# A change to a kernel

A Trainium2 kernel in Tile. Each change is traced through the code before it is run; then its result is given, and at the end why.

## The inputs

From the reference program:

~~~python
kernel_name = 'mk_adj_preln_d2_adj_512_76e627'
~~~

The reference program's inputs, by name, type and shape:

~~~text
x: float32 [4096, 512]
adj: float32 [4096, 4096]
L0_gnn_W: float32 [512, 512]
L1_gnn_weight: float32 [512, 512]
L1_gnn_bias: float32 [512]
L1_gnn_node_w: float32 [512, 1]
L1_gnn_edge_w: float32 [512, 512]
~~~

## The kernel

This version passes the check below. Parts that the changes do not touch are left out, as marked.

~~~python
# ... lines 1 to 5 stand in the diff
from concourse._compat import with_exitstack
from concourse.masks import make_identity
F32 = mybir.dt.float32
BF16 = mybir.dt.bfloat16
U32 = mybir.dt.uint32
I32 = mybir.dt.int32
AF = mybir.ActivationFunctionType
# ... lines 13 to 16 left out
P = 128
EPS = 1e-10
CLIP = 1.0 - 1e-7
LN_EPS = 1e-5
NEG_BIG = -9000000000000000.0
SEGMENTS = [0, 16, 8, 8, 7, 6, 6, 5] + [5] * 8 + [4] * 8 + [3] * 8
ROW_SLOTS = [0, 20, 14, 12, 11, 9, 9, 8, 8, 8, 6, 7, 6, 5, 5, 6, 5, 5, 5, 5, 5, 4, 5, 4] + [4] * 8
ROW_SUMS = 2
REST = 16
LIST_CAPS = (64, 24, 24, 24)
Z_MIN, Z_MAX = 1e-20, 1e30
# ... lines 28 to 33 stand in the diff
class RowMath:
    def __init__(self, nc, pool):
        self.nc, self.pool = nc, pool
    def tile(self, tag, T):
        W = T if T < 2 else -(-T // 8) * 8
        return self.pool.tile([P, W], F32, tag=f"{tag}{W}", name=tag)[:, :T]
# ... lines 40 to 85 left out
    def mul(self, a, b, T, tag="ml"):
# ... lines 87 to 89 left out
    def recip(self, a, T, tag="rc"):
# ... lines 91 to 106 left out
):
    nc = tc.nc
    N, D = x.shape
    NT = N // P
    DC = D // P
    T4 = 4
# ... lines 113 to 119 left out
    LAG = 2
    const = ctx.enter_context(tc.tile_pool(name="const", bufs=1))
# ... lines 122 to 127 left out
    def bank(tag, bufs):
        return psum.tile([P, CB], F32, tag=tag, name=tag, bufs=bufs)
# ... lines 130 to 169 left out
    with tc.tile_pool(name="ab", bufs=1) as ab:
        Y = [ab.tile([P, T2, D], F32, tag=f"Y{g}", name=f"Y{g}") for g in range(NT // T2)]
        G = [ab.tile([P, T2, 2], F32, tag=f"G{g}", name=f"G{g}") for g in range(NT // T2)]
        for g in range(NT // T2):
            xs = x_sb[g * T2 // T4][:, g * T2 % T4 : g * T2 % T4 + T2, :]
# ... lines 175 to 217 left out
        edge_sb = load_weight("w0", edge_w)
        weight_sb = load_weight("w1", weight)
        for g in range(NT // T2):
# ... lines 221 to 248 left out
            tm = ab.tile([P, T2, D], F32, tag="tm", name="tm", bufs=2)
# ... lines 250 to 278 left out
            xs = x_sb[g * T2 // T4][:, g * T2 % T4 : g * T2 % T4 + T2, :]
# ... lines 280 to 293 left out
            a = cd.tile([P, AB], F32, tag="adj", name="adj", bufs=6)
            nc.sync.dma_start(a, adj[r * P : (r + 1) * P, b * AB : (b + 1) * AB])
            adj_sb[r].append(a)
    with tc.tile_pool(name="c", bufs=1) as cp:
# ... lines 298 to 332 left out
        nc.scalar.activation(nexp, logit, AF.Exp, bias=ngm, accum_out=ls)
# ... lines 334 to 338 left out
    dp = ctx.enter_context(tc.tile_pool(name="d", bufs=1))
    bias_sb = dp.tile([P, D], F32, tag="bias", name="bias")
    nc.sync.dma_start(bias_sb, bias.partition_broadcast(P))
    e_sb, neg_max, zsum, acc, x1 = {}, {}, {}, {}, {}
# ... lines 343 to 349 left out
        ps = bank("mm", 4)
# ... lines 351 to 372 left out
    def attend(r, k):
        if k == 0:
            acc[r] = bank("sm", 2)
            x1[r] = dp.tile([P, D], F32, tag="x1", name="x1", bufs=2)
# ... lines 377 to 403 left out
    for r in range(NT):
# ... lines 405 to 407 left out
        for k in range(NCB + LAG):
            if r + 1 < NT and k < NCB:
                scores(r + 1, k)
            if k >= LAG:
                attend(r, k - LAG)
        finish(r)
@with_exitstack
def listed_path(
    ctx: ExitStack,
# ... lines 417 to 422 left out
    weight: bass.AP,
    bias: bass.AP,
# ... lines 425 to 427 left out
):
    nc = tc.nc
    N, D = x.shape
    NT = N // P
    DC = D // P
    T4 = 4
    T8 = 8
    NK = NT // T8
# ... lines 436 to 438 left out
    NS = ROW_SLOTS
    L1 = P // T8
    L2 = 2
    K2 = P // L2
    NW = N - P
    const = ctx.enter_context(tc.tile_pool(name="const", bufs=1))
    res = ctx.enter_context(tc.tile_pool(name="res", bufs=1))
    small = ctx.enter_context(tc.tile_pool(name="small", bufs=3))
    psum = ctx.enter_context(tc.tile_pool(name="psum", bufs=1, space=PSUM))
    dram = ctx.enter_context(tc.tile_pool(name="dram", bufs=1, space=DRAM))
    all_banks = [psum.tile([P, CB], F32, tag=f"bank{i}", name=f"bank{i}") for i in range(8)]
    dealt = {}
    def deal(**uses):
        for use, which in uses.items():
# ... lines 453 to 459 stand in the diff
    def rsqrt(v, T, plus=0.0, low=None):
        w = row_scalars("rs_w", T)
        if low is None:
# ... lines 463 to 468 left out
        nc.vector.tensor_scalar(guess, half, -1.0, float(0x5F3759DF), ALU.mult, ALU.add)
        y = guess.bitcast(F32)
        for _ in range(3):
# ... lines 472 to 487 left out
    ends_of = {n: segment_ends(n, P, N) for n in sorted(set(SEGMENTS)) if n}
    starts = const.tile([P, 8 * sum(ends_of)], F32, tag="starts", name="starts")
    start_of, o = {}, 0
    for n, ends in ends_of.items():
        for i, c in enumerate([P] + ends[:-1]):
            nc.gpsimd.memset(starts[:, o + 8 * i : o + 8 * i + 8], float(P * (N - c)))
# ... lines 494 to 499 left out
    nc.vector.tensor_scalar(past, row_col, 1.0 / P, float(N), ALU.mult, ALU.add)
# ... lines 501 to 508 left out
    share = const.tile([P, K2], F32, tag="share", name="share")
    nc.vector.tensor_reduce(share, ident.rearrange("p (m k) -> p k m", k=K2), AX.X, ALU.add)
# ... lines 511 to 517 left out
    over = const.tile([P, 4 * NT], F32, tag="over", name="over")
# ... lines 519 to 525 left out
    diag = const.tile([P, NT], F32, tag="diag", name="diag")
    nc.gpsimd.memset(diag[:, 0:1], 0.0)
    neg_e = const.tile([P, NT], F32, tag="neg_e", name="neg_e")
    y_end = const.tile([P, NT, 2], F32, tag="y_end", name="y_end")
# ... lines 530 to 534 left out
    g_off = [sum(NS[:t]) for t in range(NT + 1)]
# ... lines 536 to 541 left out
    vals_c = const.tile([P, NT], F32, tag="vals_c", name="vals_c")
# ... lines 543 to 552 left out
    ends = const.tile([P, NT, 2], F32, tag="ends", name="ends")
# ... lines 554 to 564 left out
    x1_dram = dram.tile([N, D], F32, tag="x1", name="x1")
# ... lines 566 to 569 left out
    def layernorm_relu(dst, xs):
        T = len(xs)
# ... lines 572 to 576 left out
        rstd, _ = rsqrt(mv[:, :T, 1], T, plus=LN_EPS)
# ... lines 578 to 605 left out
    class Ring:
        def __init__(self, rows):
            self.rows, self.next = rows, 0
        def take(self, n):
            if self.next + n > self.rows.shape[1]:
                self.next = 0
            self.next += n
            return self.rows[:, self.next - n : self.next, :]
    s_stack, a_stack = ExitStack(), ExitStack()
    s_pool = s_stack.enter_context(tc.tile_pool(name="s", bufs=1, side="right"))
    m_stack = ExitStack()
    mp = m_stack.enter_context(tc.tile_pool(name="m", bufs=1))
    m_sb = mp.tile([P, DC, D], F32, tag="m", name="m")
    rows_y = Ring(mp.tile([P, 12, YP], F32, tag="yg", name="yg"))
    a_pool = a_stack.enter_context(tc.tile_pool(name="a", bufs=1))
    ML = T8 * L2
    spread = s_pool.tile([ML, ML, K2], F32, tag="spread", name="spread")
    nc.scalar.copy(
        spread, ident[:ML, :ML].rearrange("p (m o) -> p m o", o=1).to_broadcast([ML, ML, K2])
    )
    CW = 8 * max(max(SEGMENTS[:T8]), T4 * max(SEGMENTS[T8:]))
# ... lines 627 to 629 left out
    rest_w = [REST] + [SEGMENTS[b * T8] * 8 for b in range(1, NK)]
    rest_dram = [dram.tile([T8 * P, w], F32, tag=f"rest{b}", name="rest") for b, w in enumerate(rest_w)]
    def scratch(tag, n, bufs=1, dt=F32):
        return s_pool.tile([P, CW], dt, tag=tag, name=tag, bufs=bufs)[:, :n]
    def count_positive(a):
        rows = a.shape[0]
        junk = s_pool.tile([P, CB], F32, tag="junk_l", name="junk", bufs=1)[:rows, : a.shape[1]]
        nc.vector.scalar_tensor_tensor(junk, a, 0.0, a, ALU.is_gt, ALU.bypass, accum_out=count_over()[:rows])
    def scan(t, cv, ci):
        ends = ends_of[SEGMENTS[t]]
        parts = parts_of_row[SEGMENTS[t]]
        s = 0
        for i, (c0, c1) in enumerate(zip(parts, parts[1:])):
            a = s_pool.tile([P, AW], F32, tag="adj", name="adj", bufs=3)[:, : c1 - c0]
            nc.sync.dma_start(a, adj[t * P : (t + 1) * P, c0:c1])
            junk = s_pool.tile([P, AW], BF16, tag="junk_s", name="junk", bufs=1)[:, : c1 - c0]
            nc.scalar.activation(
                junk, a, AF.Relu, scale=-1.0, accum_out=negative[:, 2 * t + i : 2 * t + i + 1]
            )
            c = c0
            while c < c1:
# ... lines 651 to 656 stand in the diff
        runs = []
        for t in tiles:
            if runs and NS[runs[-1][0]] == NS[t]:
                runs[-1][1] += 1
            else:
                runs.append([t, 1])
        return runs
    def slot_runs(tiles, W):
        for t0, T in alike(tiles):
            m = max(d for d in (1, 2, 4) if d * NS[t0] * W <= VW)
            for t in range(t0, t0 + T, m):
                yield t, min(m, t0 + T - t)
    def scan_unit(tiles):
        t0, T = tiles[0], len(tiles)
        n, K = SEGMENTS[t0], max(NS[t] for t in tiles)
        W = n * 8
# ... lines 673 to 680 stand in the diff
        nc.vector.scalar_tensor_tensor(
            by_tile(key), by_tile(ci), -float(P), start_of[n].to_broadcast([P, T, W]), ALU.mult, ALU.add
        )
        nc.vector.scalar_tensor_tensor(key, cv, 0.0, key, ALU.is_gt, ALU.mult)
        flat = lambda a: a.rearrange("p (s e) -> p s e", e=8)
        junk = flat(scratch("junk_u", T * W))
        last = flat(cv)[:, :, 7]
        nc.vector.scalar_tensor_tensor(junk[:, :, 0], last, 0.0, last, ALU.is_gt, ALU.bypass, accum_out=count_over())
        same = flat(scratch("same", T * W))[:, :, :7]
# ... lines 690 to 693 left out
        own = scratch("same", T * W)
        nc.vector.tensor_tensor(by_tile(own), by_tile(key), one_each(own_key[:, t0 : t0 + T], W), ALU.is_equal)
        junk = scratch("junk_u", T * W)
        nc.vector.tensor_mul(junk, own, cv)
# ... lines 698 to 704 stand in the diff
        for i in range(T):
            k = by_tile(key)[:, i, :]
            for r in range(R):
                best = top[:, (i * R + r) * 8 : (i * R + r + 1) * 8]
                nc.vector.max(out=best, in_=k)
                if r < R - 1:
                    left = scratch("left", W, 2)
# ... lines 712 to 714 left out
        if far:
            rest = by_tile(scratch("rest", T * W, 2))
        else:
            rest = top[:, :, K : K + REST]
            count_positive(top[:, 0, K + REST - 1 : K + REST])
        for t1, n in alike(tiles):
            K, ts = NS[t1], slice(t1 - t0, t1 - t0 + n)
            nc.vector.tensor_scalar(
                idx[:, g_off[t1] : g_off[t1 + n]].rearrange("p (t k) -> p t k", k=K),
                top[:, ts, :K],
# ... lines 725 to 729 left out
            if far:
                kth = top[:, ts, K - 1 : K].to_broadcast([P, n, W])
                nc.vector.tensor_tensor(rest[:, ts, :], by_tile(key)[:, ts, :], kth, ALU.is_lt)
        if far:
            nc.vector.tensor_mul(rest, rest, by_tile(key))
        o = t0 % T8 * P
# ... lines 736 to 742 stand in the diff
                pairs = s_pool.tile([P, VW], F32, tag="pairs", name="pairs", bufs=1)[:, : m * K * W]
                pairs = pairs.rearrange("p (t k w) -> p t k w", t=m, k=K)
                over_k = lambda a: by_tile(a)[:, i : i + m, :].rearrange("p t (o w) -> p t o w", o=1).to_broadcast(
                    [P, m, K, W]
                )
                over_w = top[:, i : i + m, :K].rearrange("p t (k o) -> p t k o", o=1).to_broadcast([P, m, K, W])
                nc.vector.tensor_tensor(pairs, over_k(key), over_w, ALU.is_equal)
                nc.vector.tensor_mul(pairs, pairs, over_k(cv))
# ... lines 751 to 757 stand in the diff
                junk = s_pool.tile([P, 8 * max(SEGMENTS)], F32, tag="junk_v", name="junk", bufs=1)[:, :W]
                nc.vector.scalar_tensor_tensor(
# ... lines 760 to 766 stand in the diff
                vals[:, g_off[t1] : g_off[t1 + n]].rearrange("p (t k) -> p t k", t=n),
# ... lines 768 to 790 stand in the diff
        k1 = s_pool.tile([P, CB], F32, tag="k1", name="k1", bufs=1)[:, : T8 * W]
        lo = 0 if b else L1
# ... lines 793 to 799 stand in the diff
        q = L1 // L2
        ps = bank("mm")
        for i in range(q):
# ... lines 803 to 808 stand in the diff
        for t in range(T8):
            nc.tensor.matmul(
                ps[:, t * K2 : (t + 1) * K2],
# ... lines 812 to 817 left out
        sh = s_pool.tile([P, CB], F32, tag="junk_l", name="sh", bufs=1).rearrange("p (g k) -> p g k", k=K2)
        nc.vector.tensor_mul(
            sh,
            ps.rearrange("p (g k) -> p g k", k=K2),
            share.rearrange("p (o k) -> p o k", o=1).to_broadcast([P, T8, K2]),
        )
# ... lines 824 to 830 stand in the diff
        cu = part("cu", U32)
        nc.vector.tensor_scalar(cu, ku, 7, None, ALU.logical_shift_right)
        nc.vector.tensor_scalar(idx_c[:, ts], cu, -1.0, float(N), ALU.mult, ALU.add)
# ... lines 834 to 836 left out
        row = part("row", F32)
        nc.vector.tensor_add(row, row_f[:, ts], row_0[:, ts])
        nc.vector.scalar_tensor_tensor(idx_v[:, ts], idx_c[:, ts], float(N), row, ALU.mult, ALU.add)
# ... lines 840 to 863 stand in the diff
        return oh
    def diagonal(pool, weight):
        d = pool.tile([P, P], F32, tag="dg", name="dg", bufs=5)
        nc.scalar.activation(d, ident, AF.Copy, scale=weight)
        return d
    w0_sb = a_pool.tile([P, DC, D], F32, tag="w0", name="w0")
    nc.sync.dma_start(w0_sb, w0.rearrange("(c p) f -> p c f", p=P))
    def first_tile_block(pool, tiles):
        n = len(tiles)
        a0 = pool.tile([P, T4, P], F32, tag="a0", name="a0", bufs=2)[:, :n, :]
        nc.sync.dma_start(
            a0, adj_t[tiles[0] * P : (tiles[-1] + 1) * P, 0:P].rearrange("(t p) i -> p t i", p=P)
# ... lines 876 to 878 left out
    def midpoint_inputs(k):
        y, sums = ys[k], sums_of[k]
        both, rec = norm(sums, 2 * T8)
        xn, mn, mss = both[:, :T8], both[:, T8:], sums[:, T8:]
# ... lines 883 to 889 stand in the diff
        gam = mul(mul(mss, sl, T8), sl, T8, "Xss")
        nc.vector.tensor_scalar(gam, gam, -1.0, 1.0, ALU.mult, ALU.add)
        nc.vector.reciprocal(gam, gam)
        gm = row_scalars("gm", T8)
        nc.vector.tensor_scalar(gm, gam, 2.0, 1e-15, ALU.mult, ALU.max)
        nc.vector.tensor_scalar(y[:, :, D], gm, -1.0, None, ALU.add)
        nc.vector.tensor_scalar(y_end[:, k * T8 : (k + 1) * T8, 0], gm, -1.0, None, ALU.add)
        sg = mul(sl, gm, T8, "sg")
        for t in range(T8):
            nc.scalar.activation(y[:, t, :D], y[:, t, :D], AF.Copy, scale=sg[:, t : t + 1])
            if t % T4 == T4 - 1:
                q = k * T8 // T4 + t // T4
                nc.scalar.dma_start(quad_rows(y_dram, q), y[:, t + 1 - T4 : t + 1, :])
# ... lines 903 to 925 stand in the diff
                nc.tensor.matmul(
# ... lines 927 to 947 stand in the diff
                ys[k] = a_pool.tile([P, T8, YP], F32, tag="y", name="y", bufs=2)
                nc.gpsimd.memset(ys[k][:, :, D + 1 :], 1.0)
                sums_of[k] = row_scalars("sums", 2 * T8)
            y, sums = ys[k], sums_of[k]
            hT = a_pool.tile([P, DC, T4 * P], F32, tag="hT", name="hT", bufs=1)
            transposed(hT, xs[q], T4)
            for t in range(T4):
                r = i * T4 + t
                junk = a_pool.tile([P, D], F32, tag="junk", name="junk", bufs=1)
                nc.scalar.activation(junk, xs[q][:, t, :], AF.Square, accum_out=sums[:, r : r + 1])
                ps = bank("acc")
                for c in range(DC):
                    nc.tensor.matmul(
                        ps, hT[:, c, t * P : (t + 1) * P], w0_sb[:, c, :], start=(c == 0), stop=(c == DC - 1)
                    )
# ... lines 963 to 985 stand in the diff
        )
    a_stack.close()
    b_stack = ExitStack()
    deal(acc=(0, 1), own=(2, 3, 4))
# ... lines 990 to 1002 stand in the diff
            for k in range(n):
# ... lines 1004 to 1020 stand in the diff
        pair = row_scalars("ends", 2 * T)
        den_in, alpha = pair[:, :T], pair[:, T:]
        o = 0
        for tiles, part in parts:
            n, r = part.shape[1], slice(tiles[0], tiles[-1] + 1)
            if tiles[0]:
                slots = slice(g_off[r.start], g_off[r.stop])
                nc.vector.tensor_mul(gam_of[:, slots], gam_of[:, slots], vals[:, slots])
                for t0, T0 in alike(range(r.start, r.stop)):
                    nc.vector.tensor_reduce(
                        den_in[:, o + t0 - r.start : o + t0 - r.start + T0],
                        gam_of[:, g_off[t0] : g_off[t0 + T0]].rearrange("p (t k) -> p t k", t=T0),
# ... lines 1033 to 1035 left out
                nc.vector.tensor_add(den_in[:, o : o + n], den_in[:, o : o + n], ends[:, r, 0])
                nc.vector.tensor_add(alpha[:, o : o + n], alpha_of[:, r], ends[:, r, 1])
            else:
                nc.vector.tensor_copy(den_in[:, o : o + n], ends[:, r, 0])
                nc.vector.tensor_copy(alpha[:, o : o + n], ends[:, r, 1])
            o += n
        raw = row_scalars("raw", T)
        for t in range(T):
            junk = bp.tile([P, D], F32, tag="junk_a", name="junk", bufs=1)
            nc.scalar.activation(junk, tm[t][:, :D], AF.Square, accum_out=raw[:, t : t + 1])
        sgn = row_scalars("sgn", T)
        nc.vector.tensor_scalar(sgn, den_in, 0.0, 2.0, ALU.is_ge, ALU.mult)
        den = row_scalars("den", T)
        nc.vector.tensor_scalar(den, den_in, -1.0, EPS, ALU.mult, ALU.max)
        nc.vector.tensor_max(den, den, den_in)
# ... lines 1051 to 1057 stand in the diff
        nc.vector.tensor_scalar(om, sq, -1.0, 1.0, ALU.mult, ALU.add)
        nc.vector.tensor_scalar(om, om, EPS, None, ALU.max)
        root, _ = norm(pair, 2 * T)
# ... lines 1061 to 1068 left out
        ls = mul(mul(mul(v, ra, T), recip(an, T), T), rd, T, "ls")
        us = row_scalars("us", T)
        for t in range(T):
# ... lines 1072 to 1081 stand in the diff
        nc.gpsimd.memset(r, 0.0)
    def attention_inputs(tiles, xs, scale):
        T, t0 = len(tiles), tiles[0]
        rows = slice(t0 * P, (t0 + T) * P)
        x1 = []
        for t in range(T):
            r = t0 + t
            xr = bp.tile([P, D], F32, tag="xr", name="xr", bufs=4)
            nc.scalar.dma_start(xr, tile_rows(x, r))
            nc.vector.scalar_tensor_tensor(xr, xs[:, t, :D], scale[:, t : t + 1], xr, ALU.mult, ALU.add)
            nc.sync.dma_start(tile_rows(x1_dram, r), xr)
            x1.append(xr)
# ... lines 1094 to 1100 stand in the diff
            r = t0 + t
            junk = bp.tile([P, D], F32, tag="junk_d", name="junk", bufs=1)
            nc.vector.scalar_tensor_tensor(
# ... lines 1104 to 1107 left out
        before = None
        for t in range(T):
            r = t0 + t
            ps = bank("own")
            for c in range(DC):
                nc.tensor.matmul(
                    ps, hT[:, c, t * P : (t + 1) * P], m_sb[:, c, :], start=(c == 0), stop=(c == DC - 1)
# ... lines 1115 to 1119 left out
            junk = bp.tile([P, D], F32, tag="junk_d", name="junk", bufs=1)
            nc.vector.scalar_tensor_tensor(
                junk, h[:, t, :D], 1.0, nw, ALU.mult, ALU.mult, accum_out=logit[:, r : r + 1]
            )
# ... lines 1124 to 1130 stand in the diff
        ps = bank("own")
        for c in range(DC):
            nc.tensor.matmul(
                ps[:, :n], gT0[:, c, :], hT[:, c, :n], start=(c == 0), stop=(c == DC - 1 and t0 == 0),
                skip_group_check=True,
            )
        p = bp.tile([P, CB], F32, tag="junk", name="p0", bufs=2)
        nc.scalar.activation(p[:, :n], ps[:, :n], AF.Exp, bias=neg_e[:, 0:1])
# ... lines 1139 to 1145 stand in the diff
        w = bp.tile([P, CB], F32, tag="junk", name="w0_", bufs=2)
        nc.vector.tensor_mul(w[:, :n], m[:, :n], a0)
        acc = bank("own")
        for t in range(T):
# ... lines 1150 to 1156 stand in the diff
        nT = bank("mm")
        nc.tensor.transpose(nT[:T, :P], neg_e[:, t0 : t0 + T], ident)
        by_row = bp.tile([P, CB], F32, tag="junk", name="by_row", bufs=2).rearrange("p (t i) -> p t i", i=P)
# ... lines 1160 to 1163 left out
        nc.tensor.matmul(
            ps[:, :n], ones4[:T, :], by_row.rearrange("p t i -> p (t i)"), start=False, stop=True,
            skip_group_check=True,
# ... lines 1167 to 1173 stand in the diff
        nc.vector.tensor_mul(hub_rows, m[:, :n], hub_rows)
        zp = bank("own")
        for t in range(T):
# ... lines 1177 to 1236 stand in the diff
    nc.vector.tensor_scalar(tiny, vpos_c, TINY, None, ALU.is_ge)
    nc.vector.scalar_tensor_tensor(tiny, vpos_c, 0.0, tiny, ALU.is_gt, ALU.subtract, accum_out=count_over())
    nc.vector.tensor_scalar(vrec, vpos_c, TINY, None, ALU.max)
    nc.vector.reciprocal(vrec, vrec)
    nc.vector.scalar_tensor_tensor(z_hub, diag, 0.0, z_hub, ALU.is_gt, ALU.add)
    own_w = const.tile([P, NT], F32, tag="own_w", name="own_w")
    nc.vector.tensor_scalar(own_w, diag, 0.0, None, ALU.max)
    deal(acc=(0, 1, 5), mm=(2, 3, 4))
    dealt["own"] = dealt["mm"]
    b_stack.close()
    m_stack.close()
# ... lines 1248 to 1255 stand in the diff
    of = [{} for _ in range(NT)]
    up = [31, 27, 19, 15, 11, 7, 5, 3, 1]
    seq = up + [t for t in range(1, NT) if t not in up]
    seq.insert(NT - 3, 0)
    assert sorted(seq) == list(range(NT))
    AHEAD = 2
    taken, done = 0, 0
    def loads(n):
        nonlocal taken
        t, own = seq[n], of[n]
        own["x1"] = rows_own["x1"][n % 5]
        if t:
            for k, m, table in (("g_own", 3, g_dram), ("h_own", 4, h_dram)):
                own[k] = rows_own[k][n % m]
                nc.sync.dma_start(own[k], tile_rows(table, t)[:, :D])
        nc.sync.dma_start(own["x1"], tile_rows(x1_dram, t))
        if not t:
            return
        own["hg"] = []
        own["gg"] = rows_g[n % len(rows_g)]
        for k in range(NS[t] + 1):
            if k == min(NS[t], 3):
                gather(own["gg"], g_dram[:, :], idx_row[:, t : t + 1], last_row)
            while taken - done >= len(rows_h):
                yield
            own["hg"].append(rows_h[taken % len(rows_h)])
            taken += 1
            i = idx[:, g_off[t] + k : g_off[t] + k + 1] if k < NS[t] else idx_c[:, t : t + 1]
            gather(own["hg"][k], h_dram[:, :], i, last_row)
    class Loader:
        def __init__(self):
            self.n, self.it = 0, loads(0)
        def run(self, last):
            while self.n <= min(last, NT - 1):
                if next(self.it, True) is None:
                    return
                self.n += 1
                if self.n < NT:
                    self.it = loads(self.n)
            assert self.n > min(last, NT - 1)
    loader = Loader()
    def products(n):
        t, own = seq[n], of[n]
        K = NS[t]
        e = own["e"] = dp.tile([P, max(NS) + 1], F32, tag="e", name="e", bufs=3)[:, : K + 1]
        for k in range(K + 1):
            other = own["g_own"] if k < K else own["gg"][:, :D]
            junk = dp.tile([P, D], F32, tag="junk", name="junk", bufs=1)
            assert k < len(own["hg"])
            nc.vector.scalar_tensor_tensor(
                junk, own["hg"][k], 1.0, other, ALU.mult, ALU.mult, accum_out=e[:, k : k + 1]
            )
            yield
    def exponentials(n):
        t, own = seq[n], of[n]
        K, e = NS[t], own["e"]
# ... lines 1312 to 1316 left out
    def entries(n):
        t, own = seq[n], of[n]
        K, e, u = NS[t], own["e"], own["u"]
# ... lines 1320 to 1324 left out
        nc.vector.tensor_mul(e[:, K:], e[:, K:], vpos_c[:, t : t + 1])
        own["oh"] = one_hot(dp, t, e[:, K:])
        for k in range(ROW_SUMS):
            nc.vector.scalar_tensor_tensor(u, own["hg"][k], e[:, k : k + 1], u, ALU.mult, ALU.add)
    def sums(n):
        nonlocal done
        t, own = seq[n], of[n]
        K = NS[t]
        ps, pe = own["sums"] = bank("acc"), bank("end")
        nc.tensor.matmul(ps, hub[:, t * P : (t + 1) * P], h0[:, :D], start=True, stop=False)
        done += ROW_SUMS
        for k in range(ROW_SUMS, K):
            nc.tensor.matmul(ps, diagonal(dp, own["e"][:, k : k + 1]), own["hg"][k], start=False, stop=False)
            done += 1
            yield
        nc.tensor.matmul(ps, own["oh"], own["hg"][K], start=False, stop=True)
        nc.tensor.matmul(pe[:, 0:1], own["oh"], vrec[:, t : t + 1], start=True, stop=True)
        done += 1
    def first_sums(n):
        zcol = dp.tile([P, P], F32, tag="zc", name="zc", bufs=1)
        nc.vector.tensor_reduce(zcol, z0.rearrange("p (g i) -> p i g", i=P), AX.X, ALU.add)
        zps = bank("end")
        nc.tensor.matmul(zps[:, 0:1], zcol, ones, start=True, stop=True)
        of[n]["sums"] = None, zps
        of[n]["u"] = u0
    def joined(n):
        t, own = seq[n], of[n]
        ps, pe = own["sums"]
# ... lines 1353 to 1362 left out
    def transposed_sums(n):
        own = of[n]
        own["uT"] = dp.tile([P, DC, P], F32, tag="uT", name="uT", bufs=3)
        chunks_transposed(own["uT"], own["u"])
    def last_product(n):
        own = of[n]
        ps = own["ps"] = bank("mm")
        for c in range(DC):
            nc.tensor.matmul(ps, own["uT"][:, c, :], weight_sb[:, c, :], start=(c == 0), stop=(c == DC - 1))
        o = own["x1"]
        nc.vector.tensor_add(o, o, bias_sb)
    def rows_out(n):
        own = of[n]
        o = own["x1"]
# ... lines 1377 to 1383 stand in the diff
    lm = row_scalars("lm", 1)
    nc.vector.tensor_reduce(lm, logit, AX.X, ALU.max)
# ... lines 1386 to 1390 left out
    nexp = row_scalars("nexp", NT)
    nc.scalar.activation(nexp, logit, AF.Exp, bias=ngm, accum_out=ls)
# ... lines 1393 to 1399 stand in the diff
            nc.scalar.memzero(r)
    loader.run(AHEAD - 1)
    for n in range(-1, NT + 2):
# ... lines 1403 to 1409 left out
        if has(n) and seq[n]:
            todo.append(sums(n))
        if has(n + 1) and seq[n + 1]:
            todo.append(products(n + 1))
        step = 0
        while todo or step <= 3:
            if step == 3 and has(n - 2):
                rows_out(n - 2)
            for it in list(todo):
                if next(it, True):
                    todo.remove(it)
# ... lines 1421 to 1430 left out
    by_hand.close()
# ... lines 1432 to 1438 left out
    nc.vector.tensor_scalar(bad, gsum, float(NT), None, ALU.is_lt)
    ov = row_scalars("ov", 1)
    nc.vector.tensor_reduce(ov, over, AX.X, ALU.add)
# ... lines 1442 to 1444 left out
    ps = bank("mm")
# ... lines 1446 to 1448 left out
def adj_preln_kernel(ctx: ExitStack, tc: tile.TileContext, *args: bass.AP):
# ... lines 1450 to 1457 left out
def kernel(x, adj, L0_gnn_W, L1_gnn_weight, L1_gnn_bias, L1_gnn_node_w, L1_gnn_edge_w):
# ... lines 1459 to 1461 left out
    adj = _np.asarray(adj)
# ... lines 1463 to 1474 left out
    for name, a in ins.items():
        a = _np.ascontiguousarray(a)
        arrays[f"in_{name}_dram"] = a
        args.append(nc.dram_tensor(f"in_{name}_dram", a.shape, mybir.dt.from_np(a.dtype), kind="ExternalInput").ap())
    shape, dtype = _OUT
    args.append(nc.dram_tensor("out_dram", shape, mybir.dt.from_np(_np.dtype(dtype)), kind="ExternalOutput").ap())
# ... lines 1481 to 1484 left out
~~~

## The check

Each version is built for the chip and then run in the instruction-level simulator with its race detector on. The run must end, and the outputs must be finite and agree with the reference within bounds. A version can fail by a data race, a semaphore race, a deadlock, NaN or inf, wrong values, a read of memory that it has not written, or a refusal by the build. The simulator fills memory that was never written with NaN and refuses most reads of bytes that still belong to an earlier tile. Tile gives a tile its slot at its first write; tiles of one tag take their slots in the order in which the code first writes them, while other ready work may be reordered; a deadlock over slots is found when the kernel is built.

## Change 1, to the kernel above

~~~diff
--- before.py
+++ after.py
@@ -1,5 +1,6 @@
-from itertools import chain, cycle
+from itertools import cycle
 from contextlib import ExitStack
+from typing import NamedTuple
 import concourse.bass as bass
 import concourse.tile as tile
 from concourse import bass_isa, mybir
@@ -28,6 +29,12 @@
 E_MAX = 80.0
 TINY = 1e-30
 ATANH_CLIP = 8.317766166719343
+class Did(NamedTuple):
+    vector: float
+    tensor: float = 0.0
+    wait: float = 0.0
+    pace: float = 0.0
+HELD = object()
 def segment_ends(n, first, last):
     a, b = first**0.5, last**0.5
     return [round((a + (b - a) * i / n) ** 2) for i in range(1, n)] + [last]
@@ -453,7 +460,7 @@
             dealt[use] = cycle([all_banks[i] for i in which])
     def bank(use):
         return next(dealt[use])
-    deal(acc=(0, 1, 2), own=(3, 4), mm=(5,), end=(6, 7))
+    deal(acc=(0, 1), first=(2,), own=(3, 4), mm=(5,), end=(6, 7))
     rm = RowMath(nc, small)
     row_scalars, artanh_clipped, tanh, mul, recip = rm.tile, rm.artanh_clipped, rm.tanh, rm.mul, rm.recip
     W16 = 2 * T8
@@ -651,6 +658,7 @@
                 seg = a[:, c - c0 : ends[s] - c0]
                 nc.vector.max(out=cv[:, s, :], in_=seg)
                 nc.vector.max_index(ci[:, s, :], cv[:, s, :], seg)
+                yield Did(0.3 + 2.1e-3 * (ends[s] - c))
                 c = ends[s]
                 s += 1
     def alike(tiles):
@@ -673,8 +681,7 @@
         cv, ci = scratch("cv", T * W, 2), scratch("ci", T * W, 2, U32)
         for i, t in enumerate(tiles):
             o = slice(i * W, (i + 1) * W)
-            scan(t, *(a[:, o].rearrange("p (n e) -> p n e", e=8) for a in (cv, ci)))
-            yield
+            yield from scan(t, *(a[:, o].rearrange("p (n e) -> p n e", e=8) for a in (cv, ci)))
         key = scratch("key", T * W, 2)
         by_tile = lambda a: a.rearrange("p (t w) -> p t w", w=W)
         one_each = lambda a, w: a.rearrange("p (t o) -> p t o", o=1).to_broadcast([P, T, w])
@@ -698,7 +705,7 @@
         nc.vector.tensor_reduce(diag[:, t0 : t0 + T], by_tile(junk), AX.X, ALU.add)
         nc.vector.tensor_sub(cv, cv, junk)
         nc.vector.scalar_tensor_tensor(key, own, 0.0, key, ALU.is_equal, ALU.mult)
-        yield
+        yield Did(3.0)
         far = t0 >= T8
         R = -(-K // 8) if far else -(-(K + REST) // 8)
         top = s_pool.tile([P, 48], F32, tag="top", name="top", bufs=2)[:, : T * R * 8]
@@ -736,7 +743,7 @@
         nc.sync.dma_start(
             rest_dram[t0 // T8][o : o + T * P, :].rearrange("(t p) w -> p t w", p=P), rest
         )
-        yield
+        yield Did(2.0)
         if far:
             for t1, m in slot_runs(tiles, W):
                 i, j, K = t1 - t0, g_off[t1], NS[t1]
@@ -751,7 +758,7 @@
                 nc.vector.tensor_reduce(
                     vals[:, j : j + m * K].rearrange("p (t k) -> p t k", k=K), pairs, AX.X, ALU.add
                 )
-                yield
+                yield Did(0.3 + 3.2e-3 * m * K * W)
         else:
             for k in range(K):
                 j = g_off[t0] + k
@@ -760,7 +767,7 @@
                     junk, key, top[:, 0, k : k + 1], cv, ALU.is_equal, ALU.mult, accum_out=vals[:, j : j + 1]
                 )
                 if k % 4 == 3:
-                    yield
+                    yield Did(1.2)
         for t1, n in alike(tiles):
             nc.vector.tensor_reduce(
                 alpha_of[:, t1 : t1 + n],
@@ -768,23 +775,46 @@
                 AX.X,
                 ALU.add,
             )
-        yield
-    def weave(main, n, *others):
-        done = [0] * len(others)
-        for i, _ in enumerate(main):
-            for o, (it, m) in enumerate(others):
-                while done[o] * n < (i + 1) * m:
-                    done[o] += 1
-                    next(it, None)
-        for it, _ in others:
-            for _ in it:
-                pass
+        yield Did(0.5)
+    class Stream:
+        def __init__(self, pieces):
+            self.pieces, self.ready, self.held, self.over = pieces, 0.0, False, False
+    now = {"DVE": 0.0, "PE": 0.0}
+    def conduct(*streams):
+        while not streams[0].over:
+            at_hand = [s for s in streams if not s.held and not s.over]
+            s = next((s for s in at_hand if s.ready <= now["DVE"]), None)
+            if s is None:
+                now["DVE"] = min(s.ready for s in at_hand)
+                continue
+            did = next(s.pieces, None)
+            if did is None:
+                s.over = True
+            elif did is HELD:
+                s.held = True
+                continue
+            else:
+                now["DVE"] += did.vector
+                if did.tensor:
+                    now["PE"] = max(now["PE"], now["DVE"]) + did.tensor
+                if did.pace:
+                    s.ready = max(s.ready + did.pace, now["DVE"] - 10.0, now["PE"] - 10.0)
+                else:
+                    s.ready = now["DVE"] + did.wait
+                    if did.tensor:
+                        s.ready = max(s.ready, now["PE"])
+            for o in streams:
+                o.held = False
+    finished = set()
+    def until(*names):
+        while not finished.issuperset(names):
+            yield HELD
     def top_rounds(lst, key, n):
         for r in range(n // 8):
             top = lst[:, r * 8 : (r + 1) * 8]
             nc.vector.max(out=top, in_=key)
             nc.vector.match_replace(out=key, in_to_replace=top, in_values=key, imm_value=0.0)
-            yield
+            yield Did(0.9)
         count_positive(key)
     def rest_lists(b):
         W = rest_w[b]
@@ -793,7 +823,7 @@
         if lo:
             nc.vector.memset(k1, 0.0)
         nc.sync.dma_start(k1[lo:, :], rest_dram[b][lo * T8 :, :].rearrange("(l r) w -> l (r w)", r=T8))
-        yield
+        yield Did(0.0, wait=6.0)
         cap = LIST_CAPS[b]
         lst = s_pool.tile([P, max(LIST_CAPS)], F32, tag="lst", name="lst", bufs=1)[:, :cap]
         yield from top_rounds(lst, k1, cap)
@@ -803,6 +833,7 @@
             nc.tensor.matmul(ps[:ML, i * cap : (i + 1) * cap], ident[:, i:P:q], lst, start=True, stop=True)
         key = s_pool.tile([P, CB], F32, tag="key2", name="key2", bufs=1)[:ML, : q * cap]
         nc.scalar.copy(key, ps[:ML, : q * cap])
+        yield Did(0.5, wait=2.5)
         lst2 = s_pool.tile([ML, K2], F32, tag="lst2", name="lst2", bufs=1)
         yield from top_rounds(lst2, key, K2)
         ps = bank("mm")
@@ -824,7 +855,7 @@
         part = lambda tag, dt: s_pool.tile([P, T8], dt, tag=tag, name=tag, bufs=1)
         kt = part("kt", F32)
         nc.vector.tensor_reduce(kt, sh, AX.X, ALU.add)
-        yield
+        yield Did(1.4)
         ts = slice(b * T8, b * T8 + T8)
         ku = part("ku", U32)
         nc.vector.tensor_copy(ku, kt)
@@ -840,24 +871,24 @@
         none = part("none", F32)
         nc.vector.tensor_scalar(none, kt, 0.0, float(N), ALU.is_equal, ALU.mult)
         nc.vector.tensor_add(idx_row[:, ts], row, none)
-        yield
         for t in range(max(b * T8, 1), b * T8 + T8):
             gather(vals_c[:, t : t + 1], adj_t_vals, idx_v[:, t : t + 1], last_entry)
-        yield
-    def lists_of(b):
-        if b:
-            units = [list(range(q * T4, q * T4 + T4)) for q in (2 * b + 1, 2 * b)]
-        else:
-            units = [[t] for t in range(T8 - 1, 0, -1)]
-        def pieces():
+        yield Did(1.5)
+    def scans():
+        for b in range(NK):
+            if b:
+                units = [list(range(q * T4, q * T4 + T4)) for q in (2 * b + 1, 2 * b)]
+            else:
+                units = [[t] for t in range(T8 - 1, 0, -1)]
             for u in units:
                 yield from scan_unit(u)
+            finished.add(f"slots{b}")
+    def rests():
+        for b in range(NK):
+            yield from until(f"slots{b}")
             yield from rest_lists(b)
-        n = 0
-        for u in units:
-            K, W = NS[u[0]], SEGMENTS[u[0]] * 8
-            n += len(u) + 3 + (len(list(slot_runs(u, W))) if b else K // 4)
-        return pieces(), n + LIST_CAPS[b] // 8 + K2 // 8 + 4
+            finished.add(f"lists{b}")
+        end_of_lists()
     def one_hot(pool, t, weight):
         oh = pool.tile([P, P], F32, tag="oh", name="oh", bufs=3)
         nc.vector.tensor_scalar(oh, rows_of, row_f[:, t : t + 1], weight, ALU.is_equal, ALU.mult)
@@ -883,7 +914,7 @@
         at = artanh_clipped(xn, T8)
         arg = mul(mul(mn, rec[:, :T8], T8), at, T8, "arg")
         th = tanh(arg, T8)
-        yield
+        yield Did(7.0, wait=3.0)
         s = mul(th, rec[:, T8:], T8, "s")
         sl = row_scalars("sl", T8)
         nc.vector.scalar_tensor_tensor(sl, mss, EPS * EPS, s, ALU.is_gt, ALU.mult)
@@ -903,23 +934,23 @@
         if k == 0:
             nc.scalar.copy(y0, y[:, 0, :YD])
         a0 = [first_tile_block(a_pool, range(4 * q, 4 * q + 4)) for q in (2 * k, 2 * k + 1)]
-        ps, pe = bank("acc"), bank("end")
+        ps, pe = bank("first"), bank("end")
         for cols, o in ((slice(0, D), ps), (slice(D, YD), pe[:, :2])):
             for t in range(T8):
                 nc.tensor.matmul(
                     o, a0[t // T4][:, t % T4, :], y[:, t, cols], start=(t == 0), stop=(t == T8 - 1)
                 )
-        yield
+        yield Did(1.5, wait=16.0)
         if k == 0:
             nc.scalar.copy(s0[:, :D], ps)
             nc.vector.tensor_copy(ends[:, 0, :], pe[:, :2])
         else:
             nc.vector.tensor_add(s0[:, :D], s0[:, :D], ps)
             nc.vector.tensor_add(ends[:, 0, :], ends[:, 0, :], pe[:, :2])
+            yield Did(0.9)
     def edge_product(edge_sb):
         edgeT = rows_y.rows.rearrange("p r d -> p (r d)")[:, : D * DC].rearrange("p (c f) -> p c f", c=DC)
         transposed(edgeT, edge_sb, DC)
-        yield
         for a in range(DC):
             ps = bank("own")
             for c in range(DC):
@@ -927,21 +958,20 @@
                     ps, edgeT[:, c, a * P : (a + 1) * P], edgeT[:, c, :], start=(c == 0), stop=(c == DC - 1)
                 )
             nc.scalar.copy(m_sb[:, a, :], ps)
-            yield
         nc.gpsimd.memset(rows_y.rows, 0.0)
     def hidden_rows():
         NQ = NT // T4
-        xs, chains = {}, []
+        xs = {}
         places = [hub[:, i * T4 * D : (i + 1) * T4 * D].rearrange("p (t d) -> p t d", d=D) for i in range(2)]
         places.append(a_pool.tile([P, T4, D], F32, tag="x", name="x"))
         def prepare(q):
             xs[q] = places[q % 3]
             nc.sync.dma_start(xs[q], quad_rows(x, q))
             layernorm_relu(xs[q], [xs[q][:, t, :] for t in range(T4)])
-        with tc.high_priority():
-            prepare(0)
+        prepare(0)
+        yield Did(6.0)
         prepare(1)
-        yield
+        yield Did(6.0, wait=2.0)
         for q in range(NQ):
             k, i = q // 2, q % 2
             if i == 0:
@@ -963,23 +993,29 @@
                 nc.scalar.copy(y[:, r, :D], ps)
                 junk = a_pool.tile([P, D], F32, tag="junk", name="junk", bufs=1)
                 nc.scalar.activation(junk, ps, AF.Square, accum_out=sums[:, T8 + r : T8 + r + 1])
+                yield Did(0.0, 4.6)
                 if t == 1 and q + 2 < NQ:
                     prepare(q + 2)
-                for c in chains:
-                    next(c, None)
-                yield
+                    yield Did(6.0, pace=0.01)
             if i:
-                chains = [midpoint_inputs(k)]
+                finished.add(f"rows{k}")
             if q == NQ - 2:
                 edge_sb = places[2]
                 nc.sync.dma_start(edge_sb, edge_w.rearrange("(c p) f -> p c f", p=P))
-        edge = edge_product(edge_sb)
-        with tc.high_priority():
-            for _ in chains[0]:
-                pass
-        for _ in edge:
-            yield
-    weave(hidden_rows(), NT + 4, lists_of(0))
+        edge_product(edge_sb)
+        yield Did(0.0)
+    def hidden_ends():
+        for k in range(NK):
+            yield from until(f"rows{k}")
+            yield Did(0.0, wait=5.0)
+            yield from midpoint_inputs(k)
+    by_hand = ExitStack()
+    by_hand.enter_context(tc.manual_schedule(engines={mybir.EngineType.DVE}))
+    s_scans, s_rests = Stream(scans()), Stream(rests())
+    s_ends = Stream(hidden_ends())
+    s_rows = Stream(hidden_rows())
+    conduct(s_rows, s_ends, s_rests, s_scans)
+    conduct(s_ends, s_rests, s_scans)
     for i in range(4):
         nc.sync.dma_start(
             hub[:, i * N // 4 : (i + 1) * N // 4], adj_t[0:P, i * N // 4 : (i + 1) * N // 4]
@@ -990,13 +1026,15 @@
     bp = b_stack.enter_context(tc.tile_pool(name="b", bufs=1))
     nw = bp.tile([P, D], F32, tag="nw", name="nw")
     nc.sync.dma_start(nw, node_w.rearrange("d one -> (d one)").partition_broadcast(P))
-    def midpoint_sums(t, dst):
+    LAG = 3
+    def midpoint_sums(t, dst, before):
         own = bp.tile([P, D], F32, tag="row", name="yown", bufs=2)
         nc.scalar.dma_start(own, tile_rows(y_dram, t)[:, :D])
         ps, pe = bank("acc"), bank("end")
         wh = hub[:, t * P : (t + 1) * P]
         nc.tensor.matmul(ps, wh, y0[:, :D], start=True, stop=False)
         nc.tensor.matmul(pe[:, :2], wh, y0[:, D:YD], start=True, stop=False)
+        oh = one_hot(bp, t, vals_c[:, t : t + 1])
         for k0 in range(0, NS[t], T4):
             n = min(T4, NS[t] - k0)
             yg, j0 = rows_y.take(n), g_off[t] + k0
@@ -1004,17 +1042,21 @@
                 j = j0 + k
                 gather(yg[:, k, :], y_dram[:, :], idx[:, j : j + 1], last_row)
                 nc.tensor.matmul(ps, diagonal(bp, vals[:, j : j + 1]), yg[:, k, :D], start=False, stop=False)
-                yield
+                yield Did(0.4 if j == g_off[t] else 0.0, 0.95, pace=1.3)
+                if k0 + k == LAG:
+                    yield from before()
             nc.scalar.copy(gam_of[:, j0 : j0 + n], yg[:, :, D])
         yg = rows_y.take(1)[:, 0, :]
         gather(yg, y_dram[:, :], idx_c[:, t : t + 1], last_row)
-        oh = one_hot(bp, t, vals_c[:, t : t + 1])
         nc.tensor.matmul(ps, oh, yg[:, :D], start=False, stop=True)
         nc.tensor.matmul(pe[:, :2], oh, yg[:, D:YD], start=False, stop=True)
-        d = diag[:, t : t + 1]
-        nc.vector.scalar_tensor_tensor(dst, own, d, ps, ALU.mult, ALU.add)
-        nc.vector.scalar_tensor_tensor(ends[:, t, :], y_end[:, t, :], d, pe[:, :2], ALU.mult, ALU.add)
-        yield
+        yield Did(0.0, 2.0, pace=1.3)
+        def rest():
+            d = diag[:, t : t + 1]
+            nc.vector.scalar_tensor_tensor(dst, own, d, ps, ALU.mult, ALU.add)
+            nc.vector.scalar_tensor_tensor(ends[:, t, :], y_end[:, t, :], d, pe[:, :2], ALU.mult, ALU.add)
+            yield Did(0.9, pace=0.01)
+        return rest
     def midpoint(parts):
         tm = [part[:, i, :] for _, part in parts for i in range(part.shape[1])]
         T = len(tm)
@@ -1051,7 +1093,7 @@
         den2 = row_scalars("den2", T)
         nc.vector.scalar_tensor_tensor(den2, sgn, -1.0, den, ALU.add, ALU.mult)
         rd = recip(den2, T, "rd")
-        yield
+        yield Did(3.5, wait=5.0)
         pair = row_scalars("pair", 2 * T)
         sq, om = pair[:, :T], pair[:, T:]
         nc.vector.tensor_mul(sq, mul(raw, rd, T), rd)
@@ -1072,10 +1114,10 @@
             nc.scalar.activation(tm[t][:, :D], tm[t][:, :D], AF.Relu, scale=ls[:, t : t + 1])
             junk = bp.tile([P, D], F32, tag="junk_a", name="junk", bufs=1)
             nc.scalar.activation(junk, tm[t][:, :D], AF.Square, accum_out=us[:, t : t + 1])
-        yield
+        yield Did(10.0, wait=1.4 * T)
         un, ru = norm(us, T)
         th = tanh(un, T)
-        yield
+        yield Did(2.0, wait=2.5)
         return mul(th, ru, T, "f")
     rows_gt = [bp.tile([P, YP], F32, tag=f"gt{i}", name="gt") for i in range(2)]
     for r in rows_gt:
@@ -1094,7 +1136,7 @@
         h = xs
         layernorm_relu(h, x1)
         nc.sync.dma_start(h_dram[rows, :].rearrange("(t p) d -> p t d", p=P), h[:, :, :D])
-        yield
+        yield Did(2.5 + 1.7 * T, wait=2.0)
         hT = bp.tile([P, DC, T4 * P], F32, tag="hT", name="hT", bufs=1)
         transposed(hT, h, T)
         def edge_rows(t, ps, gt):
@@ -1124,7 +1166,8 @@
             if before:
                 edge_rows(*before)
             before = (t, ps, gt)
-            yield
+            yield Did(1.7, 4.3)
+        yield Did(0.0, wait=1.5)
         edge_rows(*before)
         n = T * P
         a0 = first_tile_block(bp, tiles).rearrange("p t i -> p (t i)")
@@ -1139,7 +1182,7 @@
         tp = bank("own")
         for t in range(T):
             nc.tensor.transpose(tp[:, t * P : (t + 1) * P], p[:, t * P : (t + 1) * P], ident)
-        yield
+        yield Did(1.0, 2.5, wait=3.5)
         m = bp.tile([P, CB], F32, tag="junk", name="m0", bufs=2)
         nc.vector.scalar_tensor_tensor(m[:, :n], a0, 0.0, tp[:, :n], ALU.is_gt, ALU.mult)
         nc.vector.tensor_add(z0[:, :n], z0[:, :n], m[:, :n])
@@ -1150,7 +1193,7 @@
             nc.tensor.matmul(
                 acc, w[:, t * P : (t + 1) * P], h[:, t, :D], start=(t == 0), stop=(t == T - 1)
             )
-        yield
+        yield Did(2.0, 0.95 * T, wait=2.0)
         nc.vector.tensor_add(u0, u0, acc)
         if t0 == 0:
             return
@@ -1167,7 +1210,7 @@
         )
         p = bp.tile([P, CB], F32, tag="junk", name="ph", bufs=2)
         nc.scalar.activation(p[:, :n], ps[:, :n], AF.Exp)
-        yield
+        yield Did(1.3, 1.0, wait=2.0)
         m = bp.tile([P, CB], F32, tag="junk", name="mh", bufs=2)
         hub_rows = hub[:, rows]
         nc.vector.scalar_tensor_tensor(m[:, :n], hub_rows, 0.0, p[:, :n], ALU.is_gt, ALU.mult)
@@ -1177,60 +1220,60 @@
             nc.tensor.matmul(
                 zp[:, t : t + 1], m[:, t * P : (t + 1) * P], ones, start=True, stop=True, skip_group_check=True
             )
-        yield
+        yield Did(1.3, 0.6, wait=1.5)
         nc.vector.tensor_copy(z_hub[:, t0 : t0 + T], zp[:, :T])
     tm0 = s0[:, :D].rearrange("p (t d) -> p t d", t=1)
-    def first_tile():
-        f = yield from midpoint([([0], tm0)])
-        yield from attention_inputs([0], tm0, f)
     units = [list(range(k * T8, k * T8 + T8)) for k in range(NK - 1)]
     units += [list(range(24, 28)), [28, 29], [30, 31]]
     assert sorted(t for unit in units for t in unit) == list(range(NT))
     parts_of = {}
     def unit_sums(u):
-        parts_of[u] = []
+        parts_of[u] = [] if u else [([0], tm0)]
+        before = lambda: ()
         for i in range(0, len(units[u]), T4):
             tiles = [t for t in units[u][i : i + T4] if t]
             tm = bp.tile([P, T4, D], F32, tag="tm", name="tm", bufs=3)[:, : len(tiles), :]
             parts_of[u].append((tiles, tm))
             for i, t in enumerate(tiles):
-                yield from midpoint_sums(t, tm[:, i, :])
-    def unit_groups(u):
-        return sum(NS[t] + 1 for t in units[u])
+                before = yield from midpoint_sums(t, tm[:, i, :], before)
+        yield Did(0.0, wait=5.0)
+        yield from before()
     def unit_inputs(u):
-        yield
         f = yield from midpoint(parts_of[u])
         o = 0
         for tiles, tm in parts_of[u]:
             yield from attention_inputs(tiles, tm, f[:, o : o + len(tiles)])
             o += len(tiles)
-    def pieces_of(u):
-        return 5 + sum(len(tiles) + 5 for tiles, _ in parts_of[u])
-    weave(unit_sums(0), unit_groups(0), (first_tile(), 12), lists_of(1))
-    for u in (1, 2):
-        weave(unit_sums(u), unit_groups(u), (unit_inputs(u - 1), pieces_of(u - 1)), lists_of(u + 1))
-    s_stack.close()
-    hp = ctx.enter_context(tc.tile_pool(name="hp", bufs=1, side="right"))
-    rows_h = [hp.tile([P, D], F32, tag=f"hg{i}", name="hg") for i in range(16)]
-    for r in rows_h:
-        nc.scalar.memzero(r)
-    weight_sb = hp.tile([P, DC, D], F32, tag="weight", name="weight")
-    nc.sync.dma_start(weight_sb, weight.rearrange("(c p) f -> p c f", p=P))
-    bias_sb = hp.tile([P, D], F32, tag="bias", name="bias")
-    nc.sync.dma_start(bias_sb, bias.partition_broadcast(P))
-    rows_own = {k: [hp.tile([P, D], F32, tag=f"{k}{i}", name=k) for i in range(2)] for k in ("x1", "g_own", "h_own")}
-    c2 = unit_inputs(2)
-    def some_of(it, n):
-        for _ in range(n):
-            next(it, None)
-            yield
-    n = pieces_of(2)
-    weave(unit_sums(3), unit_groups(3), (some_of(c2, n * 2 // 3), n * 2 // 3))
-    weave(unit_sums(4), unit_groups(4), (c2, n - n * 2 // 3))
-    weave(unit_sums(5), unit_groups(5), (unit_inputs(3), pieces_of(3)))
-    for u in (4, 5):
-        for _ in unit_inputs(u):
-            pass
+    late = {}
+    def end_of_lists():
+        s_stack.close()
+        hp = ctx.enter_context(tc.tile_pool(name="hp", bufs=1, side="right"))
+        rows_h = [hp.tile([P, D], F32, tag=f"hg{i}", name="hg") for i in range(16)]
+        for r in rows_h:
+            nc.scalar.memzero(r)
+        weight_sb = hp.tile([P, DC, D], F32, tag="weight", name="weight")
+        nc.sync.dma_start(weight_sb, weight.rearrange("(c p) f -> p c f", p=P))
+        bias_sb = hp.tile([P, D], F32, tag="bias", name="bias")
+        nc.sync.dma_start(bias_sb, bias.partition_broadcast(P))
+        rows_own = {
+            k: [hp.tile([P, D], F32, tag=f"{k}{i}", name=k) for i in range(2)] for k in ("x1", "g_own", "h_own")
+        }
+        late.update(rows_h=rows_h, weight_sb=weight_sb, bias_sb=bias_sb, rows_own=rows_own)
+    def all_sums():
+        for u in range(len(units)):
+            yield from until(f"lists{min(u, NK - 1)}")
+            yield from unit_sums(u)
+            finished.add(f"sums{u}")
+    def all_inputs():
+        for u in range(len(units)):
+            yield from until(f"sums{u}")
+            yield from unit_inputs(u)
+    s_inputs = Stream(all_inputs())
+    s_sums = Stream(all_sums())
+    s_sums.ready = s_inputs.ready = now["DVE"]
+    conduct(s_inputs, s_sums, s_rests, s_scans)
+    by_hand.close()
+    rows_h, weight_sb, bias_sb, rows_own = (late[k] for k in ("rows_h", "weight_sb", "bias_sb", "rows_own"))
     nc.vector.tensor_scalar(vpos, vals, 0.0, None, ALU.max)
     nc.vector.tensor_scalar(vpos_c, vals_c, 0.0, None, ALU.max)
     tiny = bp.tile([P, NT], F32, tag="tiny", name="tiny")
@@ -1248,8 +1291,8 @@
     dp = ctx.enter_context(tc.tile_pool(name="d", bufs=1))
     for k, n in (("x1", 5), ("g_own", 3), ("h_own", 4)):
         rows_own[k] += [dp.tile([P, D], F32, tag=f"{k}{i}", name=k) for i in range(2, n)]
-    late = [dp.tile([P, D], F32, tag=f"hg{i}", name="hg") for i in range(30)]
-    rows_h += late
+    rows_d = [dp.tile([P, D], F32, tag=f"hg{i}", name="hg") for i in range(30)]
+    rows_h += rows_d
     rows_g = [dp.tile([P, YP], F32, tag=f"gg{i}", name="gg") for i in range(3)]
     h0 = s0
     z_all = dp.tile([P, NT], F32, tag="z_all", name="z_all")
@@ -1377,7 +1420,6 @@
         nc.vector.scalar_tensor_tensor(o, own["ps"], own["co"], o, ALU.mult, ALU.add)
         nc.sync.dma_start(tile_rows(out, seq[n]), o)
         own.clear()
-    by_hand = ExitStack()
     by_hand.enter_context(
         tc.manual_schedule(engines={mybir.EngineType.DVE, mybir.EngineType.PE, mybir.EngineType.Activation, mybir.EngineType.Pool})
     )
@@ -1393,7 +1435,7 @@
     gs = row_scalars("gs", 1)
     nc.gpsimd.partition_all_reduce(gs, ls, P, bass_isa.ReduceOp.add)
     nc.vector.tensor_scalar(natt, nexp, recip(gs, 1), None, ALU.mult)
-    for i, r in enumerate(rows_g + late):
+    for i, r in enumerate(rows_g + rows_d):
         if i % 2:
             nc.vector.memset(r, 0.0)
         else:
~~~

### Trace

1. Hunks in order.
- Imports, the `Did` tuple and `HELD`: host-side only.
- `deal`: `acc` goes from banks 0,1,2 to 0,1, and bank 2 becomes `first`.
- `scan` yields per segment; `scan_unit` yields costs.
- `weave` is replaced by `Stream`, `conduct` and `until`, which fix the emission order by a cost model.
- `rest_lists` becomes its own stream beside the scans, on tags `k1`, `lst`, `key2`, `lst2`, `junk_l` and bank 5.
- `midpoint_inputs` and `hidden_rows` are separate streams, with `ps` in `first`.
- `manual_schedule(engines={DVE})` opens before the streams and closes after the last `conduct`.
- `midpoint_sums` moves `one_hot` early and defers its last two DVE operations as `rest()`.
- `parts_of[0]` gains tile 0.
- `end_of_lists` closes `s_pool` and opens `hp`.
- The old `late` list becomes `rows_d`.

2. Can `conduct` call `min` on nothing? That needs every unfinished stream held. Inputs wait for `sums{u}`, sums for `lists{..}`, rests for `slots{b}`, and scans wait for nothing. Each real piece clears `held`. In the first conduct, `rows{k}` comes from the rows stream, which never holds. No empty `min` arises.

3. Are `late[...]` and the pool order sound? `finished.add("lists3")` and `end_of_lists()` run in one resumption. Scans have emitted everything by `slots3`. Inputs cannot end before sums 5, hence not before `lists3`. So `s_stack.close()` comes after all `s_pool` use is emitted and `late` is filled before it is read. `rows_g + rows_d` replaces `rows_g + late`, the same 33 tiles.

4. Do rests and scans share live tiles? `junk_l` is taken by `count_positive` and by `sh`. `sh` is written and reduced to `kt` before any yield. In bank 5, the first `ps` is copied before its yield and the second is read by `tensor_mul(sh, ...)` before `Did(1.4)`. `nT = bank("mm")` in `attention_inputs` has no printed yield before its matmul. These close.

5. Bank 2: `midpoint_inputs(k)` writes `first`, waits 16 and reads it. Only this serial stream names `first`, and the second conduct ends with `s_ends` over, so the later `own=(2,3,4)` does not meet it. `pe` is in bank 6 or 7. The body of `transposed` is left out, so its bank is unknown here.

6. Deferred `rest()`: does tile t+2 take the accumulator of tile t too early? The callback runs when `k0 + k == LAG`, that is slot 3. The smallest NS for t≥1 is 4, so slot 3 always exists. Tile 1 uses banks 0 and 6, tile 2 uses 1 and 7, `rest(1)` is emitted in tile 2, and tile 3 then takes bank 0. `yown` has two slots and the same distance. The last tile's callback follows the loop. `yield from ()` serves the first. This closes.

7. Slots of `tm`: `bp.tile([P, T4, D], ..., tag="tm", bufs=3)`. Numbered by first write, tm1 is tiles 1-3, tm2 is 4-7, tm3 is 8-11, tm4 is 12-15, tm5 is 16-19, tm6 is 20-23, tm7 is 24-27, tm8 is 28,29 and tm9 is 30,31. The first write is DVE's `scalar_tensor_tensor(dst, own, d, ps, ...)`. tm4 therefore needs the slot of tm1. The last uses of tm1 are in `attention_inputs([1,2,3])`: DVE reads `xs[:, t, :D]`, ScalarE normalises into `h = xs`, DVE reads `h` for `logit` and in `edge_rows`, and then PE reads `h[:, t, :D]`. With DVE scheduled by hand, the emission order decides: is tm4's write emitted after those DVE reads?

8. Inputs of unit 0 start at `sums0`. `midpoint` has T=8: 3.5+5, 10+11.2, 2+2.5, about 34 in all. Tile 0 now comes first: 4.2+2, then 1.7+4.3, 1.5, 1+3.5, 2+2, about 22. Tiles 1-3 then take 7.6+2, three times 6, and 1.5. The last DVE read of tm1 is emitted at about 34+22+29=85, and later if PE backlog delays it.

9. Sums of unit 1: NS is 8,8,6,7,6 for tiles 8-12, so with one extra step each there are 9+9+7+8+7=40 paced steps. `rest(12)` follows four steps of tile 13. At pace 1.3 this is 44×1.3, about 57. The PE load is 0.95 per 1.3, and the throttle acts only on a backlog over 10. So tm4's write is emitted about 28 before tm1's reads end, unless `lists1` holds sums 1 back by that much.

10. When is `lists1` done? Rows take about 147 on PE, plus six `prepare` steps of 6 after the first two, start-up, rounding to pieces, and about 33 for the last ends: near 250. Rows and ends use about 86 of DVE there. Block 0 needs about 136 of scans and 18 of rests, so it is done near the end of this phase. Sums 0 then has 83+7=90 steps, 117 plus 5. Block 1 needs 8×(8.33+1.5)=79 of scans and about 19 for the rest of its units, then about 22 for rests, with little other DVE load: near 115 to 120. So `lists1` arrives about when sums 0 ends, and sums 1 is hardly held.

If phase A were 50 shorter, `lists0` would come later. That shifts sums 0 as well, and scans of block 1 still fill its 122. The conclusion stands.

11. Step 10 uses rough totals, so a second place is a useful test: tm8 (unit 4) needs tm5, which is released in inputs 2. Once `lists3` is there, sums 3 takes 20×1.3+5 and tm8's write follows about 12 later, near 43. Inputs 2 needs 34 for its midpoint and about 45 for its first part. Inputs 1 must also be over first. This place is near or past the same fault.

12. What follows at tm4? The in-order DVE stream holds the write to tm4, which waits for tm1's slot. The release of tm1 needs DVE reads placed behind that write in the same stream. `weave` tied both progressions by counts: tm1's reads ended near 45% of the inputs while tm4's write came near 70% of the sums. It also left DVE free to reorder. Nothing in `conduct` looks at `tm` slots; `until("sums{u}")` restrains inputs only, and sums are restrained only by lists.

13. Other places: `ys` with two slots is paced at about 50 per k against about 40 of ends work, and its first writer is gpsimd, which is not scheduled by hand. `small` tiles held across yields in `midpoint_inputs` share no printed tag with the layernorm of the rows stream. The internals of `norm` and `rsqrt` are partly left out.

14. Weighing: the bank and naming changes close. The open fault is the three-slot `tm` tag under a fixed DVE order, where the modelled order puts tm4's first write ahead of tm1's last DVE reads. The cycle would be found when the kernel is built. The doubt lies in the timing totals. The forecast is a deadlock over slots.

Verdict before the run: it deadlocks (chance of passing: 30 in 100).

### Result

The version deadlocked.

~~~text
DeadlockException: Deadlock detected!
Tile a0_4234 (needed by I-4235, InstDMACopy from kernel.py::905) is waiting for a slot of tag 'a0' (without tag= or offset=, a tile's tag is its name) of pool 'b' (bufs=2); all of that tag's slots are held by a0_3493, a0_3794.
Tile xr_3869 (needed by I-3870, InstDMACopy from kernel.py::1132) is waiting for a slot of tag 'xr' (without tag= or offset=, a tile's tag is its name) of pool 'b' (bufs=4); all of that tag's slots are held by xr_3607, xr_3611, xr_3615, xr_3865.
Tile yown_3547 (needed by I-3548, InstDMACopy from kernel.py::1032) is waiting for a slot of tag 'row' of pool 'b' (bufs=2); all of that tag's slots are held by yown_3442, yown_3502.
Tile tm_3441 (needed by I-3530, InstTensorScalarPtr from kernel.py::1056) is waiting for a slot of tag 'tm' (without tag= or offset=, a tile's tag is its name) of pool 'b' (bufs=3); all of that tag's slots are held by tm_2219, tm_2598, tm_2967.
Tile dg_3597 (needed by I-3598, InstActivation from kernel.py::898) is waiting for a slot of tag 'dg' (without tag= or offset=, a tile's tag is its name) of pool 'b' (bufs=5); all of that tag's slots are held by dg_3554, dg_3566, dg_3570, dg_3574, dg_3583.
Tile adj_3720 (needed by I-3721, InstDMACopy from kernel.py::651) is waiting for a slot of tag 'adj' (without tag= or offset=, a tile's tag is its name) of pool 's' (bufs=3); all of that tag's slots are held by adj_3541, adj_3600, adj_3684.
If the tiles on a line above must be live at the same time, raise bufs= for their tag or give some of them another tag.
  line 1523, in kernel: with tile.TileContext(nc) as tc:
~~~

## Trying a fix

Steps 7 to 9 and 12 found this fault. The waiting `tm_3441` is tm4, whose first write is I-3530; `tm_2219`, `tm_2598` and `tm_2967` are tm1 to tm3. The reads freeing tm1 follow in DVE order, as the later number `xr_3607` suggests. Sums must wait for those inputs.

~~~diff
--- before.py
+++ after.py
@@ -1228,9 +1228,15 @@
     assert sorted(t for unit in units for t in unit) == list(range(NT))
     parts_of = {}
+    tm_firsts = []
     def unit_sums(u):
         parts_of[u] = [] if u else [([0], tm0)]
+        if not u:
+            tm_firsts.clear()
         before = lambda: ()
         for i in range(0, len(units[u]), T4):
             tiles = [t for t in units[u][i : i + T4] if t]
+            if len(tm_firsts) >= 3:
+                yield from until(f"inputs{tm_firsts[-3]}")
+            tm_firsts.append(tiles[0])
             tm = bp.tile([P, T4, D], F32, tag="tm", name="tm", bufs=3)[:, : len(tiles), :]
             parts_of[u].append((tiles, tm))
@@ -1244,4 +1250,5 @@
         for tiles, tm in parts_of[u]:
             yield from attention_inputs(tiles, tm, f[:, o : o + len(tiles)])
+            finished.add(f"inputs{tiles[0]}")
             o += len(tiles)
     late = {}
~~~

Each `tm` part from the fourth on now begins only after the inputs three parts earlier are emitted, so no DVE write waits for reads behind it. The gates are tiles 1, 4, 8, 12, 16 and 20; each belongs to a unit whose sums are already finished, so `conduct` cannot run empty. Space is unchanged. The risk is another slot cycle or a fault later in the kernel that this deadlock hid, perhaps in left-out code. Chance of passing: 72 in 100.

The patched version passed the check.

The patched version passed, in the simulator and not on a chip: `tm_3441` no longer deadlocks, and no fault hidden behind it showed. The patch cures the fault for the check. It gives up some overlap, holding a part's loads and sums along with its first write, and the pending `before()` too. `tm_firsts.clear()` does nothing, for the list is still empty then. No hunk was tested alone.

## Why change 1 failed

The rule comes from the code and the message: a Vector order fixed by hand must not put a slot's next first write before Vector work that the slot's release needs. `conduct` counts modelled time and never `tm` slots. Before the change, `weave` tied sums to inputs by counts, and `manual_schedule` with DVE was entered only after these streams, so Vector work could still be reordered.

On a chip. The build stops while the instructions are being ordered, so no program exists and nothing reaches a chip.

The trace in hindsight. The cause was reached. Steps 7 to 9 decided it, and their sums hold: 40 paced steps plus 4 give 57, against 34+22+29=85 for the inputs.

Step 13 is loose in "about 40 of ends work": the declared costs for k of 1 or more are 5+7+3+1.5+16+0.9=33.4, against about 49 for the rows; its conclusion stands.

The result settles step 10's doubt whether `lists1` would hold sums 1 back long enough: it did not. Step 10 rested on rough totals. Step 11's second place, tm8 against tm5, was not reached by the failing build; the patched version guards it by the same `until`. Steps 5 and 13 noted left-out bodies (`transposed`, `norm`, `rsqrt`).

To carry over. When a change fixes an engine's order by hand and interleaves producer and consumer streams by estimated time, check for each shared tag that the write reusing a slot is emitted after all of that engine's work needed to release it. A cost model may happen to give such an order; a gate such as `until` gives it whatever the modelled times are.
